# A change to a kernel

A Trainium2 kernel in raw Bass. Each change is traced through the code before it is run; then its result is given, and at the end why.

## The inputs

From the reference program:

~~~python
kernel_name = 'mk_adj_resnorm_d2_adj_r2_a765ba'
_drawn_inputs = setup_inputs
def setup_inputs(seed: int=0):
    np.random.seed(seed)
    _w = jnp.asarray
    def _rec_inputs():
        import jax
        import jax.numpy as jnp
        _gk = jax.random.key(seed)
        x = -0.0005207 + 1.001 * jax.random.normal(jax.random.fold_in(_gk, 1), (2048, 256), jnp.float32)
        _w = (1.0 + jnp.arange(2048, dtype=jnp.float32)) ** (-0.5)
        _w = _w / _w.mean()
        _pij = jnp.clip(0.00195312 * _w[:, None] * _w[None, :], 0.0, 1.0)
        _a = jax.random.uniform(jax.random.fold_in(_gk, 2), (2048, 2048)) < _pij
        adj = _a.astype(jnp.int32)
        return (x, adj)
    x, adj = _rec_inputs()
    def _L0_gnn_setup():
        import jax, jax.numpy as jnp
        import numpy as np
        HEAD_SIZE = 8
        QK_DIM = 256
        V_DIM = 256
        N = 2048
        ATT_DIM = QK_DIM // HEAD_SIZE
        SCALE = ATT_DIM ** (-0.5)
        NEG_FILL = jnp.float32(-9000000000000000.0)
        key = jax.random.key(seed)
        k1, k2, k3, k4 = jax.random.split(key, 4)
        x1 = jax.random.normal(k1, (N, QK_DIM), dtype=jnp.float32)
        x2 = jax.random.normal(k2, (N, QK_DIM), dtype=jnp.float32)
        v = jax.random.normal(k3, (N, V_DIM), dtype=jnp.float32)
        adj = jax.random.randint(k4, (N, N), 0, 2, dtype=jnp.int32)
        return {'x1': x1, 'x2': x2, 'v': v, 'adj': adj}
    _L0_gnn_all = _L0_gnn_setup()
    _L0_gnn_in = {k: v for k, v in _L0_gnn_all.items() if k in ('x2', 'v')}
    del _L0_gnn_all
    def _L1_gnn_setup():
        import jax, jax.numpy as jnp
        import numpy as np
        B, IN_F, OUT_F, H = (1024, 256, 256, 8)
        D = OUT_F // H
        key = jax.random.key(seed)
        ks = jax.random.split(key, 4)
        x = jax.random.normal(ks[0], (B, IN_F), dtype=jnp.float32)
        W_w = jax.random.normal(ks[1], (OUT_F, IN_F), dtype=jnp.float32) * (1.0 / np.sqrt(IN_F))
        W_b = jnp.zeros((OUT_F,), dtype=jnp.float32)
        a = jax.random.normal(ks[2], (2 * D, 1), dtype=jnp.float32) * 0.1
        adj = jax.random.randint(ks[3], (B, B), 0, 2, dtype=jnp.int32)
        return {'x': x, 'adj': adj, 'W_w': W_w, 'W_b': W_b, 'a': a}
    _L1_gnn_all = _L1_gnn_setup()
    _L1_gnn_in = {k: v for k, v in _L1_gnn_all.items() if k in ('W_w', 'W_b', 'a')}
    del _L1_gnn_all
    return {'x': x, 'adj': adj, 'L0_gnn_x2': _L0_gnn_in['x2'], 'L0_gnn_v': _L0_gnn_in['v'], 'L1_gnn_W_w': _L1_gnn_in['W_w'], 'L1_gnn_W_b': _L1_gnn_in['W_b'], 'L1_gnn_a': _L1_gnn_in['a']}
def setup_inputs(seed=0):
    import zlib
    import numpy as np
    out = dict(_drawn_inputs(seed))
    spreads = {'L1_gnn_W_b': (0.0, 0.1)}
    factors = {}
    for name, (base, spread) in spreads.items():
        noise = np.random.default_rng([zlib.crc32(name.encode()), seed]).standard_normal(out[name].shape)
        drawn = base * np.exp(spread * noise) if base else spread * noise
        out[name] = jnp.asarray(drawn.astype(out[name].dtype))
    for name, factor in factors.items():
        out[name] = (out[name] * factor).astype(out[name].dtype)
    return out
~~~

## The kernel

This version passes the check below. Parts that the changes do not touch are left out, as marked.

~~~python
from contextlib import ExitStack
import concourse.bass as bass
from concourse import mybir
F32 = mybir.dt.float32
BF16 = mybir.dt.bfloat16
I32 = mybir.dt.int32
I16 = mybir.dt.int16
ALU = mybir.AluOpType
ACT = mybir.ActivationFunctionType
AX_X = mybir.AxisListType.X
ts = bass.ts
P = 128
H = 8
SLOPE = 0.2
EPS = 1e-5
NEG0 = 9000000000000000.0
NEG1 = 1000000000.0
STEPS = (1 + 3 * H + 5, 1 + 5 * H + 8)
ELU_AT = 1 + 5 * H + 1
BIG = 2.0 ** 100
TINY = 1e-30
TOP = 8
RUN = 16
RING = (24, 44)
TURNED = 24
WEIGHTED = (3, 10)
PLACES_AHEAD = 64
CHUNKS = (16, 8, 6, 5, 5, 4, 4, 4, 4, 4, 3, 3, 3, 3, 3, 3)
SEGS = (16,) + (8,) * 2 + (4,) * 7 + (2,) * 6
BIG_TILE = 0
GROUPS = ((1,), (0,), (10, 11, 12, 13), (6, 7, 8, 9), (4, 5), (2, 3), (14, 15))
KEEP = (24, 0, 16, 16, 24, 24, 16)
BIG_GROUP = 1
REACH = (32, 128, 32, 32, 32, 32, 32)
RUN_ON = 10
AHEAD = 1.5
FORESIGHT = 0.1
V_FIRST = 15
LATER = {"rows": 2.0, "sign": 20.0, "norm": 0.5, ("gather", 0): 2.0, ("weigh", 0): -20.0, ("sums", 0): 2.0, ("turn", 0): 1.0, ("fill", 0): 5.0,
         "turn_pens": 0.5, "evac": 20.0, ("back", 1): 0.5, "elu": 1.0, "emit": 2.0}
class Steps:
    def __init__(self, eng, sem, base=0):
        self.eng, self.sem, self.base, self.n = eng, sem, base, 0
    def did(self, ins):
        ins.then_inc(self.sem, 1)
        self.n += 1
    def wait(self, but=0):
        if self.base + self.n - but > 0:
            self.eng.wait_ge(self.sem, self.base + self.n - but)
class Plan:
    def __init__(self):
        self.order = [t for g in GROUPS for t in g]
        self.k0, self.q0, self.C, self.c_first, self.first = [], [], [], {}, {}
        q = k = 0
        for g in GROUPS:
            self.k0.append(k)
            self.q0.append(q)
            c = 0
            for t in g:
                self.c_first[t], self.first[t] = c, q + c
                c += CHUNKS[t]
            self.C.append(c)
            q += c
            k += len(g)
        self.n_chunks = q
        self.batches, self.batch0, self.batch_of, self.reports = {}, {}, {}, []
        for layer in range(2):
            for g in range(len(GROUPS)):
                self.batch0[layer, g] = len(self.reports)
                ends = [self.c_first[t] + CHUNKS[t] for t in GROUPS[g]]
                pairs, c = [], 0
                while c < self.C[g]:
                    q = self.q0[g] + c
                    m = 2 if c + 1 < self.C[g] and q % RING[layer] != RING[layer] - 1 else 1
                    pairs.append((c, m))
                    for j in range(m):
                        self.batch_of[layer, q + j] = len(self.reports)
                    self.reports.append(layer == 0 or c % 8 == 6 or any(c < e <= c + m for e in ends))
                    c += m
                self.batches[layer, g] = pairs
        self.batch0[2, 0] = len(self.reports)
        self.pieces = {}
        i = 0
        for g in range(len(GROUPS)):
            self.pieces[g] = []
            for t in GROUPS[g]:
                for c in range(0, CHUNKS[t], 8):
                    self.pieces[g].append((self.order.index(t), i, c, min(8, CHUNKS[t] - c)))
                    i += 1
        self.n_pieces = i
        self.quads = {}
        for g in range(len(GROUPS)):
            quads, c = [], 0
            while c < self.C[g]:
                q = self.q0[g] + c
                m = min(4, self.C[g] - c, TURNED - q % TURNED)
                quads.append((q, m))
                c += m
            self.quads[g] = quads
        self.pens_at, at = [], 0
        for x in REACH:
            self.pens_at.append((at, at + P + 2 * x))
            at += 2 * P + 3 * x
        self.pens_width = at
        self.pen_turns = [[(0, 1)] if 2 * P + 3 * x <= 512 else [(0,), (1,)] for x in REACH]
    def reporting(self, b):
        return b + self.reports[b:].index(True)
    def reports_by(self, b):
        return sum(self.reports[:self.reporting(b) + 1])
    def weighed_into(self, b):
        n0 = self.batch0[1, 0]
        return b % WEIGHTED[0] if b < n0 else (b - n0) % WEIGHTED[1]
    def place_before(self, b):
        return max([i for i in range(b) if self.weighed_into(i) == self.weighed_into(b)], default=None)
    def behind(self, q):
        return sum(self.q0[g] + self.C[g] + RUN_ON <= q for g in range(len(GROUPS)))
    def pieces_by(self, g):
        return sum(len(self.pieces[i]) for i in range(g + 1))
    def group_of_k(self, k):
        return [g for g in range(len(GROUPS)) if self.k0[g] <= k][-1]
    def group_of_q(self, q):
        return [g for g in range(len(GROUPS)) if self.q0[g] <= q][-1]
    def tile_in_group(self, g, c):
        return [i for i, t in enumerate(GROUPS[g]) if self.c_first[t] <= c][-1]
    def found_by(self, q):
        g = self.group_of_q(q)
        if g == BIG_GROUP:
            return g + (q - self.q0[g]) // 4 + 1
        return g + 1 + (3 if g > BIG_GROUP else 0)
    def ended_in(self, layer, g, i):
        c0, m = self.batches[layer, g][i]
        return [self.k0[g] + j for j, t in enumerate(GROUPS[g]) if c0 < self.c_first[t] + CHUNKS[t] <= c0 + m]
class Order:
    def __init__(self):
        self.stages, self.last = {}, {}
    def put(self, engine, time, rank, stage, *after, lag=0.15, holds=None, frees=None):
        after = {a for a in after if a}
        rank += LATER.get(stage[:2], LATER.get(stage[0], 0.0))
        if stage[0] in self.last:
            after.add(self.last[stage[0]])
        self.last[stage[0]] = stage
        self.stages[stage] = (engine, time, rank, after, lag, holds, frees)
    def chains(self, followers):
        open_ends = {stage: len(followers.get(stage, [])) for stage in self.stages}
        done = [stage for stage, n in open_ends.items() if n == 0]
        chain = {}
        for stage in done:
            engine, time, _, after, lag, _, _ = self.stages[stage]
            chain[stage] = time + max((chain[f] + (0.0 if self.stages[f][0] == engine else lag) for f in followers.get(stage, [])), default=0.0)
            for a in after:
                open_ends[a] -= 1
                if open_ends[a] == 0:
                    done.append(a)
        return chain
    def flat(self):
        followers, missing, ready = {}, {}, {}
        for stage, (_, _, _, after, _, _, _) in self.stages.items():
# ... lines 158 to 165 left out
        for stage, n in missing.items():
# ... lines 167 to 169 left out
        def earliest(stage):
            holds = self.stages[stage][5]
            return max(ready[stage], free[holds]) if holds else ready[stage]
# ... lines 173 to 192 left out
def all_stages(plan):
    NG, NK, NQ = len(GROUPS), len(plan.order), plan.n_chunks
    o = Order()
    put = o.put
    parts_of = [4 if SEGS[t] > 4 else 2 for t in plan.order]
    where = [(layer, g, i) for layer in range(2) for g in range(NG) for i in range(len(plan.batches[layer, g]))]
    def last_rows(k):
        return ("rows", k, parts_of[k] - 1, parts_of[k])
    def piece(i):
        return [p for g in range(NG) for p in plan.pieces[g] if p[1] == i][0]
    def listed(q):
        g = plan.group_of_q(q)
        return ("find_big", (q - plan.q0[g]) // 4 * 4 + 3) if g == BIG_GROUP else ("find", g)
    def turned(layer, q):
        if layer:
            return ("choose", q)
        return [("copy_edges", a, m) for g in range(NG) for a, m in plan.quads[g] if a <= q < a + m][0]
    def last_pens(name, g):
        return (name, g, len(plan.pen_turns[g]) - 1)
    def scored(b):
        _, g, i = where[b]
        return ("score", 0, g, i // 2 * 2)
    def last_sums(layer, k):
        return ("sums",) + [w for w in where if w[0] == layer and k in plan.ended_in(*w)][0]
    def list_stages(g):
        n, k0, rank = len(GROUPS[g]), plan.k0[g], g - AHEAD
# ... lines 219 to 246 left out
                put("DVE", 0.62, rank, ("find_big", c), ("copy_big", c))
    def gather_stages(layer, g):
        for q in range(plan.q0[g], plan.q0[g] + plan.C[g]):
            after = [("weigh",) + where[plan.batch_of[layer, q - RING[layer]]]] if q >= RING[layer] else []
            if layer == 0:
                after += [listed(q), ("mean_v", 3) if q >= V_FIRST else None]
            else:
                after += [("store", NK - 1), ("weigh",) + where[len(where) // 2 - 1], ("back", 1, plan.behind(q) - 1) if plan.behind(q) else None]
            put("POOL", 1.25, 100 * layer + g, ("gather", layer, q), *after, lag=2.5)
    def edge_stages(layer, g):
        n, rank = layer * NG + g, 100 * layer + g
        early = rank - (1.3 if layer else 0.3)
        b0, nb = plan.batch0[layer, g], len(plan.batches[layer, g])
        last = ("weigh",) + where[b0 + nb - 1]
        if layer == 0:
            m, k0 = len(GROUPS[g]), plan.k0[g]
            put("POOL", 0.6 * m, rank - 0.5, ("left_1", g), ("x", g), ("queries", g - 2, len(plan.batches[0, g - 2]) - 1) if g >= 2 else None)
            put("POOL", 0.6 * m, rank - 0.5, ("left_2", g), ("left_1", g))
            for i, (c0, m) in enumerate(plan.batches[0, g]):
                put("PE", 0.36 * m, rank, ("queries", g, i), ("left_2", g), ("move", g), scored(b0 + i - 2) if b0 + i >= 2 else None)
            for i in range(0, nb, 2):
                some = plan.batches[0, g][i:i + 2]
                c = some[-1][0] + some[-1][1]
                put("DVE", 0.62 * sum(m for _, m in some) + 0.05, rank, ("score", 0, g, i), ("queries", g, i + len(some) - 1), ("gather", 0, plan.q0[g] + c - 1),
                    ("turn", 0, g - 2) if g >= 2 else None)
            scores = o.last["score"]
        else:
            put("DVE", 0.65, early, ("score", 1, g), ("add_src", g), ("gather", 1, (plan.q0[g] + plan.C[g] - 1) | 1), ("turn",) + divmod(n - 2, NG))
            scores = ("score", 1, g)
        for q, m in plan.quads[g] if layer == 0 else []:
            put("PE", 0.1 * m + 0.15, rank + 0.5, ("turn_edges", q, m), ("move", g), holds="pt")
            before = ("sums",) + where[plan.batch_of[0, q + m - 1 - TURNED]] if q + m > TURNED else None
            put("ACT", 0.13 * m + 0.1, rank + 0.5, ("copy_edges", q, m), ("turn_edges", q, m), before, frees="pt")
        one_before = bank_before(plan, n)
        put("PE", 0.7, early, ("turn", layer, g), scores, one_before and ("weigh",) + where[one_before - 1], listed(NQ - 1) if n == NG - 1 else None)
        put("DVE", 2.0 if g == BIG_GROUP else 1.4, early, ("scan", layer, g), ("turn", layer, g), last_pens("copy_pens", g), ("exp",) + divmod(n - 1, NG) if n else None)
        put("ACT", 0.35, early, ("exp", layer, g), ("scan", layer, g), ("back",) + divmod(n - 1, NG) if n else None)
        put("PE", 0.5, early, ("back", layer, g), ("exp", layer, g))
        for i, (c0, m) in enumerate(plan.batches[layer, g]):
            b = b0 + i
            had = plan.place_before(b)
            put("DVE", 0.34 * m, rank - 0.1, ("weigh", layer, g, i), ("back", layer, g), ("sums",) + where[plan.reporting(had)] if had is not None else None)
            firsts = [plan.k0[g] + j for j, t in enumerate(GROUPS[g]) if c0 <= plan.c_first[t] < c0 + m]
            for k in firsts:
                before = layer * NK + k - 2
                put("ACT", 0.3, rank - 0.5, ("diagonal", layer, k), ("filled", g), (("norm" if before < NK + 1 else "norm_a"), (before - 1) % NK) if before >= 1 else None)
                free = ("norm" if before < NK else "norm_a", before % NK) if before >= 0 else None
                put("PE", 0.6, rank - 0.2, ("fill", layer, k), ("diagonal", layer, k), ("copy_mean", layer), free)
            put("PE", 0.62 * m, rank - 0.1, ("sums", layer, g, i), ("weigh", layer, g, i), turned(layer, plan.q0[g] + c0 + m - 1), *[("fill", layer, k) for k in firsts])
    def tile_stages(layer, k, rank):
        end = last_sums(layer, k)
        if layer == 0:
            put("DVE", 1.2, rank - 0.2, ("norm", k), end, ("x", plan.group_of_k(k)), ("normed", k - 4) if k >= 4 else None)
            put("ACT", 1.0, rank - 0.3, ("spread_of", k), ("norm", k), ("project", k - 2) if k >= 2 else None)
            put("POOL", 1.1 if ends_layer(k) else 1.4, rank - 0.3, ("shift", k), ("spread_of", k))
            put("DVE" if ends_layer(k) else "ACT", 0.4 if ends_layer(k) else 0.65, rank - 0.3, ("normed", k), ("shift", k))
            bank = None if k == NK - 1 else "pt"
            put("PE", 0.75, rank - 0.2, ("turn_norm", k), ("normed", k), scored(len(plan.reports) // 2 - 1) if bank is None else None, holds=bank)
            put("ACT", 0.9, rank - 0.3, ("copy_norm", k), ("turn_norm", k), ("project", k - 2) if k >= 2 else None, frees=bank)
            put("PE", 1.7 if k < 8 else 2.25, rank - 0.2, ("project", k), ("copy_norm", k), None if bank is None else ("evac", k - 1) if k else ("copy_big", CHUNKS[BIG_TILE] - 1))
            put("ACT", 0.7, rank - 0.3, ("evac", k), ("project", k), ("store", k - 2) if k >= 2 else None)
            put("SP", 0.5, rank - 2, ("store", k), ("evac", k), lag=2.2)
            g = plan.group_of_k(k)
            if k == plan.k0[g] + len(GROUPS[g]) - 1:
                put("POOL", 0.7, rank - 0.3, ("spread", g), ("evac", k))
        else:
            put("DVE", 0.7, rank - 0.2, ("norm_a", k), end, ("emit", k - 4) if k >= 4 else ("normed", NK - 4 + k))
            put("ACT", 0.9, rank - 0.3, ("elu", k), ("norm_a", k), ("norm_b", k - 2) if k >= 2 else None)
            put("DVE", 1.05, rank - 0.2, ("norm_b", k), ("elu", k))
            put("ACT", 1.0, rank - 0.3, ("spread_of_b", k), ("norm_b", k))
            if k % 2:
                put("ACT", 0.5, rank - 0.3, ("guess", k // 2), ("spread_of_b", k))
                put("DVE", 0.8, rank - 0.3, ("refine", k // 2), ("guess", k // 2))
            put("ACT", 0.65, rank - 0.3, ("emit", k), ("refine", k // 2), ("out", k - 2) if k >= 2 else None)
            put("SP", 0.5, rank - 2, ("out", k), ("emit", k), lag=2.2)
# ... lines 322 to 354 left out
def ends_layer(k):
    return k >= len(CHUNKS) - len(GROUPS[-1])
def bank_of(n):
    return 1 if n >= len(GROUPS) - 1 and (n - len(GROUPS) + 1) % 2 == 0 else 0
def bank_before(plan, n):
    same = [i for i in range(n) if bank_of(i) == bank_of(n)]
    return plan.batch0[divmod(same[-1] + 1, len(GROUPS))] if same else 0
def general_pass(nc, block, x, xT, adj, kT, v, wT, w_b, a, out, sdT_dram, needed, out_stored, seen):
    N, C = x.shape
    D = C // H
    NT = N // P
    NB = N // 512
    SCALE = float(D) ** -0.5
    with ExitStack() as ctx:
        def sb(name, shape, dt=F32):
            return ctx.enter_context(nc.sbuf_tensor(name, shape, dt))
        def psum(name, shape):
            return ctx.enter_context(nc.psum_tensor(name, shape, F32))
        def sem(name):
            return ctx.enter_context(nc.semaphore(name))
# ... lines 375 to 382 left out
        fill = sb("fill", [P, N])
# ... lines 384 to 411 left out
        S = [{n: sem(f"{n}{layer}") for n in names} for layer in range(2)]
# ... lines 413 to 636 left out
def edge_pass(nc, block, x, adj, kv, w_nat, wT, w_b, a, out, table, needed, out_stored):
    seen = {}
    N, C = x.shape
    D = C // H
    NT = N // P
    D1 = D + 1
    CV = H * D1
    CG = CV + H
    CX = CG + H
    SCALE = float(D) ** -0.5
    plan = Plan()
    NG = len(GROUPS)
    MAXG = max(len(g) for g in GROUPS)
    MAXK = max(KEEP)
    M0 = TOP * SEGS[BIG_TILE] * 2
    with ExitStack() as ctx:
        def sb(name, shape, dt=F32):
            return ctx.enter_context(nc.sbuf_tensor(name, shape, dt))
        def psum(name, shape):
            return ctx.enter_context(nc.psum_tensor(name, shape, F32))
        def sem(name):
            return ctx.enter_context(nc.semaphore(name))
# ... lines 659 to 732 left out
        ring = sb("e_ring", [P, RING[0], C + CV])
# ... lines 734 to 742 left out
        weighted_0 = sb("e_weighted", [P, WEIGHTED[0], 2 * CV])
        left_flat = left[:].rearrange("p a b k c -> p (a b k c)")
        weighted = [weighted_0[:, i, :] for i in range(WEIGHTED[0])] + [left_flat[:, C + i * 2 * CV:C + (i + 1) * 2 * CV] for i in range(WEIGHTED[1] - WEIGHTED[0])]
        rden = sb("e_rden", [P, H])
        y = sb("e_y", [P, 4, C])
        below_zero = left[:, 0, 0, 0, :]
        elu = prod[:, 0, :].rearrange("p (i c) -> p i c", c=C)
# ... lines 750 to 769 left out
        softmax = [pc, pl]
        place_banks = [pl, pj]
        S = {}
        def s(name):
            if name not in S:
                S[name] = sem("e_" + name)
            return S[name]
# ... lines 777 to 783 left out
        for stage in stages:
# ... lines 785 to 787 left out
            elif stage[0] == "turn_src":
                turns_before[stage], src_turns_before[stage] = u, u_src
                u_src += 1
        def turn_bank_free(eng, stage):
            at_least(eng, "turns_copied", turns_before[stage])
            at_least(eng, "src_added", src_turns_before[stage])
        def edges_turned(q):
            return [turns_before[st] for st in turns_before if st[0] == "turn_edges" and st[1] <= q < st[1] + st[2]][0]
        def pens_turned(g):
            return turns_before["turn_pens", g, len(plan.pen_turns[g]) - 1]
        def sel(q):
            return sel_rows[:, q * P:(q + 1) * P]
        def landing(layer, q):
            return ring_loaded[q % RING[0] if layer == 0 else q % RING[1] // 2]
        def arrived(eng, layer, q):
            if layer == 0:
                eng.wait_ge(landing(0, q), 16 * (q // RING[0] + 1))
            else:
                before = len([i for i in range(plan.n_chunks) if i % RING[0] == q % RING[1] // 2])
                eng.wait_ge(landing(1, q), 16 * before + 32 * (q // RING[1] + 1))
        def at_least(eng, name, n):
            if n > 0:
                eng.wait_ge(s(name), n)
        def lens(g):
            return len(GROUPS[g]), plan.k0[g], plan.q0[g], plan.C[g]
        def pens_at(g, i):
            at = plan.pens_at[g][i]
            return at, at + P + (2 - i) * REACH[g]
        def width(g):
            return 3 if g == BIG_GROUP else KEEP[g] + 3
        def selection(layer, q, m):
            if layer and q < PLACES_AHEAD:
                return search[:, q:q + m, :]
            at = q - PLACES_AHEAD if layer else q % TURNED
            return sel_edges[:, at:at + m, :]
        def codes_in(ap):
            return ap.bitcast(I16).rearrange("p (n e) -> p n e", e=2)[:, :, 0]
        def upper(ap):
            return ap.bitcast(BF16).rearrange("p k (c e) -> p k c e", e=2)[:, :, :, 1]
        def norm_bank(k):
            return pq[1] if k == NT - 1 else pt
        def row_bank(k):
            return pq[0] if k == NT - 1 else pj
        def by_head(ap):
            return ap.rearrange("p (h d) -> p h d", d=D)
        @block.sync
        def _(sp):
            def load_adj(k):
                t = plan.order[k]
                if k >= 2:
                    sp.wait_ge(s("sgn_ready"), k - 1)
                sp.dma_start(adj_tile[:, k % 2, :], adj[t * P:(t + 1) * P, :]).then_inc(adj_loaded[k % 2], 16)
            def load_x(g):
                n, k0, _, _ = lens(g)
                t0 = GROUPS[g][0]
                sp.dma_start(xres[:, k0:k0 + n, :], x[t0 * P:(t0 + n) * P, :].rearrange("(t p) c -> p t c", p=P)).then_inc(x_loaded[g], 16)
# ... lines 844 to 880 left out
        def _(pool):
# ... lines 882 to 889 left out
            nc.gpsimd.affine_select(out=ident[:], in_=ident[:], compare_op=ALU.not_equal, fill=1.0, base=0,
                                    pattern=[[-1, P]], channel_multiplier=1).then_inc(s("const_ready"), 1)
            nc.gpsimd.iota(edge_at[:], pattern=[[P, 16]], base=0, channel_multiplier=1, allow_small_or_imprecise_dtypes=True).then_inc(s("const_ready"), 1)
            nc.gpsimd.iota(place_no[:], pattern=[[1, MAXK]], base=0, channel_multiplier=0, allow_small_or_imprecise_dtypes=True).then_inc(s("const_ready"), 1)
            nc.gpsimd.iota(row_no[:], pattern=[[1, P]], base=1, channel_multiplier=0, allow_small_or_imprecise_dtypes=True).then_inc(s("const_ready"), 1)
            nc.gpsimd.iota(sign_row[:, :, 1], pattern=[[0, NT]], base=1, channel_multiplier=1, allow_small_or_imprecise_dtypes=True).then_inc(s("const_ready"), 1)
            nc.gpsimd.iota(part_no[:], pattern=[[0, 1]], base=0, channel_multiplier=1, allow_small_or_imprecise_dtypes=True).then_inc(s("const_ready"), 1)
            for k, t in enumerate(plan.order):
                nc.gpsimd.memset(tile_base[:, k:k + 1], float(P * plan.c_first[t])).then_inc(s("const_ready"), 1)
# ... lines 899 to 904 left out
            nc.gpsimd.memset(a_diag[:], 0.0).then_inc(s("cleared"), 1)
            nc.gpsimd.memset(w_ext[:, :, 0:CV], 0.0).then_inc(s("cleared"), 1)
            nc.gpsimd.memset(b_row[:, 0:CV], 0.0).then_inc(s("cleared"), 1)
            pool.wait_ge(s("cleared"), 3)
            nc.gpsimd.memset(b_row[:, 0:CV].rearrange("p (h e) -> p h e", e=D1)[:, :, D:D1], 1.0).then_inc(s("cleared"), 1)
            nc.gpsimd.memset(eps[:], EPS).then_inc(s("const_ready"), 1)
            nc.gpsimd.memset(minus_half[:], -0.5).then_inc(s("const_ready"), 1)
            for k, t in enumerate(plan.order):
                nc.gpsimd.memset(caps[:, k:k + 1], float(P * CHUNKS[t]) + 0.75).then_inc(s("const_ready"), 1)
            for stage in stages:
                if stage[0] == "gather":
                    _, layer, q = stage
                    if q >= RING[layer]:
                        pool.wait_ge(s("weighted_ready"), plan.batch_of[layer, q - RING[layer]] + 1)
                    if layer == 0:
                        pool.wait_ge(s("found"), plan.found_by(q))
                        if q >= V_FIRST:
                            pool.wait_ge(s("mean_summed"), 1)
                    elif q == 0:
                        for i in range(2):
                            pool.wait_ge(table_stored[i], 16 * (NT // 2))
                        pool.wait_ge(s("weighted_ready"), plan.batch0[1, 0])
                    if layer and plan.behind(q) > plan.behind(q - 1):
                        pool.wait_ge(s("weight_turned"), NG + plan.behind(q))
                    nc.gpsimd.indirect_dma_start(out=rings[layer][:, q % RING[layer], :], out_offset=None, in_=kv if layer == 0 else table,
                                                 in_offset=bass.IndirectOffsetOnAxis(ap=col_i[:, q:q + 1], axis=0)).then_inc(landing(layer, q), 16)
                elif stage[0] == "left_1":
# ... lines 932 to 934 left out
                    if g >= 2:
                        pool.wait_ge(s("queries_moved"), plan.batch0[0, g - 1])
                    own.did(nc.gpsimd.tensor_tensor(left[:, g % 2, 0, 0:n, :], xres[:, k0:k0 + n, :], upper(xres[:, k0:k0 + n, :]), ALU.subtract))
                    own.wait()
# ... lines 939 to 968 left out
                elif stage[0] == "filled":
                    g = stage[1]
                    n, k0, _, _ = lens(g)
                    pool.wait_ge(s("sgn_ready"), k0 + n)
                    nc.gpsimd.tensor_scalar(filled[:, k0:k0 + n], signs[:, k0:k0 + n], 0.0, TINY, ALU.is_equal, ALU.max).then_inc(s("filled_ready"), 1)
                elif stage[0] == "flags":
                    g = stage[1]
# ... lines 976 to 986 left out
                elif stage[0] == "bad":
                    pool.wait_ge(s("mid_ready"), NG)
                    pool.wait_ge(s("kept_checked"), NG - 1)
                    pool.wait_ge(s("const_ready"), N_CONST)
                    own.wait()
# ... lines 992 to 998 left out
                    own.did(nc.gpsimd.tensor_scalar(bad[:, 2, :], found_n[:], 0.0, 0.0, ALU.is_equal, ALU.is_equal))
                    own.wait()
                    nc.gpsimd.tensor_scalar(bad[:, 1, :], end[:], 0.0, None, ALU.is_gt).then_inc(s("bad_ready"), 1)
                elif stage[0] == "spread":
                    g = stage[1]
                    n, k0, _, _ = lens(g)
                    pool.wait_ge(s("h_ready"), k0 + n)
                    some = [src_parts[:, i, k0:k0 + n, :] for i in range(3)]
                    own.did(nc.gpsimd.tensor_tensor(some[1], some[0], upper(some[0]), ALU.subtract))
                    own.wait()
                    nc.gpsimd.tensor_tensor(some[2], some[1], upper(some[1]), ALU.subtract).then_inc(s("src_parts_ready"), 1)
        @block.scalar
        def _(act):
            own = Steps(act, s("act_step"))
            nc.scalar.preload_act_table_set("natural_log_exp_and_others")
            for stage in stages:
# ... lines 1015 to 1019 left out
                elif stage[0] == "count":
# ... lines 1021 to 1024 left out
                    own.did(nc.scalar.activation(half[:, ks], signs[:, ks], ACT.Copy, bias=-0.25, scale=0.5))
                    nc.scalar.activation(middle[:, ks], signs[:, ks], ACT.Copy, bias=0.5, scale=0.5).then_inc(s("counted"), 1)
                elif stage[0] == "check":
                    g = stage[1]
                    n, k0, _, _ = lens(g)
                    K = KEEP[g]
# ... lines 1031 to 1052 left out
                elif stage[0] == "copy_pens":
                    g, i = stage[1:3]
                    CH = plan.C[g] * H
                    n = pens_at(g, plan.pen_turns[g][i][-1])[1] - pens_at(g, plan.pen_turns[g][i][0])[0]
                    at = pens_at(g, plan.pen_turns[g][i][0])[0]
                    act.wait_ge(s("edges_turned"), turns_before["turn_pens", g, i] + 1)
                    nc.scalar.copy(pens[0:CH, at:at + n], pt[0:CH, 0:n]).then_inc(s("turns_copied"), 1)
                elif stage[0] == "copy_edges":
                    _, q, m = stage
                    act.wait_ge(s("edges_turned"), turns_before["turn_edges", q, m] + 1)
                    if q + m > TURNED:
                        act.wait_ge(s("sums_done"), plan.reports_by(plan.batch_of[0, q + m - 1 - TURNED]))
                    nc.scalar.copy(selection(0, q, m).rearrange("p c r -> p (c r)"), pt[:, 0:m * P]).then_inc(s("turns_copied"), 1)
                elif stage[0] == "copy_w":
                    act.wait_ge(s("w_summed"), 1)
                    for k in range(2):
                        nc.scalar.copy(w_ext[:, k, CV:CX], pj[:, k * 2 * H:(k + 1) * 2 * H]).then_inc(s("w_ready"), 1)
                    nc.scalar.copy(b_row[:, CV:CX], pj[0:3, 4 * H:6 * H]).then_inc(s("w_ready"), 1)
                elif stage[0] == "copy_mean":
                    act.wait_ge(s("mean_summed"), stage[1] + 1)
                    at_least(act, "sums_read", stage[1] * NT)
                    nc.scalar.activation(mean_row[:], pj[:, 0:CV], ACT.Copy, scale=(1.0, 1.0 / N)[stage[1]]).then_inc(s("mean_ready"), 1)
                elif stage[0] == "exp":
                    _, layer, g = stage
                    n = layer * NG + g
                    CH = plan.C[g] * H
                    act.wait_ge(s("shifted_ready"), n + 1)
                    at_least(act, "weight_turned", n)
                    nc.scalar.activation(weight_t[0:CH, :], shifted[0:CH, :], ACT.Exp, scale=SCALE if layer == 0 else 1.0).then_inc(s("exp_ready"), 1)
                elif stage[0] == "spread_of":
                    k = stage[1]
                    one = slice(k % 4, k % 4 + 1)
                    act.wait_ge(s("z_ready"), k + 1)
# ... lines 1086 to 1100 left out
                elif stage[0] == "normed" and not ends_layer(stage[1]):
                    k = stage[1]
                    act.wait_ge(s("shift_ready"), k + 1)
                    nc.scalar.activation(xres[:, k, :], y[:, k % 4, :], ACT.Identity, bias=shift[:, k % 4:k % 4 + 1], scale=rstd[:, k % 4:k % 4 + 1]).then_inc(s("normed"), 1)
                elif stage[0] == "copy_norm":
                    k = stage[1]
# ... lines 1107 to 1110 left out
                    own.did(nc.scalar.activation(xts[k % 2][:, 0:P], norm_bank(k)[:, 0:P], ACT.Copy, accum_out=x_sums[:, 0, k:k + 1]))
                    nc.scalar.activation(xts[k % 2][:, P:C], norm_bank(k)[:, P:C], ACT.Copy, accum_out=x_sums[:, 1, k:k + 1]).then_inc(s("turns_copied"), 1)
                    own.wait()
                elif stage[0] == "evac":
# ... lines 1115 to 1144 left out
        def _(pe):
            for stage in stages:
# ... lines 1147 to 1155 left out
                elif stage[0] == "move":
                    g = stage[1]
                    n, k0, q0, C_g = lens(g)
                    W = width(g)
# ... lines 1160 to 1181 left out
                elif stage[0] == "turn_pens":
                    g, i = stage[1:3]
                    CH, X = plan.C[g] * H, REACH[g]
# ... lines 1185 to 1252 left out
                elif stage[0] == "turn":
                    _, layer, g = stage
                    n = layer * NG + g
                    CH = plan.C[g] * H
                    pe.wait_ge(s("scores_ready"), n + 1)
                    at_least(pe, "weighted_ready", bank_before(plan, n))
                    if n == NG - 1:
                        pe.wait_ge(s("list_read"), NG)
                    for j in range(3):
                        last = nc.tensor.transpose(softmax[bank_of(n)][0:CH, j * P:(j + 1) * P], score[:, n % 2, j:j + plan.C[g], :].rearrange("p c h -> p (c h)"), ident[:])
                    last.then_inc(s("scores_turned"), 1)
                elif stage[0] == "back":
                    _, layer, g = stage
                    n = layer * NG + g
                    CH = plan.C[g] * H
                    pe.wait_ge(s("exp_ready"), n + 1)
                    nc.tensor.transpose(softmax[bank_of(n)][:, 0:CH], weight_t[0:CH, :], ident[0:CH, 0:CH]).then_inc(s("weight_turned"), 1)
                elif stage[0] == "fill":
                    _, layer, k = stage
# ... lines 1272 to 1276 left out
                elif stage[0] == "sums":
# ... lines 1278 to 1281 left out
                    for j in range(m):
# ... lines 1283 to 1286 left out
                        t = plan.order[k]
                        final = c == plan.c_first[t] + CHUNKS[t] - 1
                        if j == 0:
                            pe.wait_ge(s("weighted_ready"), b + 1)
                        if layer == 0:
                            pe.wait_ge(s("turns_copied"), edges_turned(q) + 1)
                        else:
                            pe.wait_ge(s("chosen"), q + 1)
                        last = nc.tensor.matmul(po[n % 2][:, 0:CV], selection(layer, q, 1)[:, 0, :], weighted[plan.weighed_into(b)][:, j * CV:(j + 1) * CV], start=False, stop=final)
                    if plan.reports[b]:
                        last.then_inc(s("sums_done"), 1)
                elif stage[0] == "turn_norm":
                    k = stage[1]
                    pe.wait_ge(s("normed"), k + 1)
                    if k == NT - 1:
                        pe.wait_ge(s("queries_read"), plan.batch0[1, 0])
                    else:
                        turn_bank_free(pe, stage)
# ... lines 1305 to 1325 left out
        def _(dve):
            v = nc.vector
            st = Steps(dve, s("dve_step"))
            def with_x(k):
                return v.scalar_tensor_tensor(out=y[:, k % 4, :], in0=y[:, k % 4, :], scalar=1.0, in1=xres[:, k, :],
                                              op0=ALU.mult, op1=ALU.add, accum_out=total[:, k % 4:k % 4 + 1])
            def divide(n, k):
                t = plan.order[k]
                dve.wait_ge(s("sums_done"), plan.reports_by(plan.batch_of[n // NT, plan.first[t] + CHUNKS[t] - 1]))
                sums = po[n % 2][:, 0:CV].rearrange("p (h d) -> p h d", d=D1)
                st.did(v.reciprocal(rden[:], sums[:, :, D]))
                st.wait()
                v.tensor_tensor(by_head(y[:, k % 4, :]), sums[:, :, 0:D], rden[:].unsqueeze(2).to_broadcast([P, H, D]), ALU.mult).then_inc(s("sums_read"), 1)
                dve.wait_ge(s("sums_read"), n + 1)
# ... lines 1340 to 1342 left out
            for stage in stages:
# ... lines 1344 to 1408 left out
                elif stage[0] == "place":
                    g = stage[1]
                    n, k0, _, _ = lens(g)
                    K, W = width(g) - 3, width(g)
# ... lines 1413 to 1427 left out
                elif stage[0] == "pack":
                    g = stage[1]
                    n, k0, _, _ = lens(g)
                    K, W = width(g) - 3, width(g)
# ... lines 1432 to 1442 left out
                elif stage[0] == "find":
# ... lines 1444 to 1456 left out
                    else:
                        K, W = KEEP[g], width(g)
# ... lines 1459 to 1525 left out
                elif stage[0] == "scan":
                    _, layer, g = stage
                    n = layer * NG + g
                    CH, X = plan.C[g] * H, REACH[g]
# ... lines 1530 to 1541 left out
                    at_least(dve, "exp_ready", n)
                    v.tensor_tensor(shifted[0:CH, :], turned[0:CH, P:2 * P], run[0:CH, X:X + P], ALU.subtract).then_inc(s("shifted_ready"), 1)
                    dve.wait_ge(s("shifted_ready"), n + 1)
                elif stage[0] == "add_src":
# ... lines 1546 to 1549 left out
                elif stage[0] == "choose":
# ... lines 1551 to 1556 left out
                    elif q == PLACES_AHEAD:
                        dve.wait_ge(s("sums_done"), plan.batch0[1, 0])
                    v.tensor_scalar(selection(1, q, 1)[:, 0, :], row_no[:], row_of[:, q:q + 1], None, ALU.is_equal).then_inc(s("chosen"), 1)
                elif stage[0] == "weigh":
                    _, layer, g, i = stage
                    q0 = plan.q0[g]
                    n = layer * NG + g
# ... lines 1564 to 1566 left out
                    lo = C if layer == 0 else 0
                    dve.wait_ge(s("weight_turned"), n + 1)
                    had = plan.place_before(b)
                    if had is not None:
                        dve.wait_ge(s("sums_done"), plan.reports_by(had))
                    v.tensor_tensor(weighted[plan.weighed_into(b)][:, 0:m * CV].rearrange("p (c h d) -> p c h d", c=m, d=D1), rings[layer][:, at:at + m, lo:lo + CV].rearrange("p c (h d) -> p c h d", d=D1),
                                    softmax[bank_of(n)][:, c0 * H:(c0 + m) * H].rearrange("p (c h) -> p c h", h=H).unsqueeze(3).to_broadcast([P, m, H, D1]), ALU.mult).then_inc(s("weighted_ready"), 1)
                elif stage[0] == "norm":
                    k = stage[1]
# ... lines 1576 to 1624 left out
N_BELOW = 2
N_LIST = 26
N_CONST = 45
def resnorm_gnn(nc, x, xT, adj, kv, kT, v, w_nat, wT, w_b, a, out, table, sdT_dram):
    with nc.sbuf_tensor("needed", [1, 1], I32) as needed:
        with nc.semaphore("out_stored_even") as even, nc.semaphore("out_stored_odd") as odd:
            with nc.Block() as block:
                seen = edge_pass(nc, block, x, adj, kv, w_nat, wT, w_b, a, out, table, needed[:], [even, odd])
                general_pass(nc, block, x, xT, adj, kT, v, wT, w_b, a, out, sdT_dram, needed[:], [even, odd], seen)
def kernel(x, adj, L0_gnn_x2, L0_gnn_v, L1_gnn_W_w, L1_gnn_W_b, L1_gnn_a):
# ... lines 1635 to 1646 left out
    for name, arr in laid_out.items():
        arr = np.ascontiguousarray(arr)
        arrays[f"in_{name}"] = arr
        args.append(nc.dram_tensor(f"in_{name}", arr.shape, mybir.dt.from_np(arr.dtype), kind="ExternalInput").ap())
    N, C = x.shape
    args.append(nc.dram_tensor("out_0", x.shape, F32, kind="ExternalOutput").ap())
    args.append(nc.dram_tensor("table", (N, C + 2 * H), F32, kind="Internal").ap())
    args.append(nc.dram_tensor("sdT_dram", (H, N), F32, kind="Internal").ap())
# ... lines 1655 to 1657 left out
~~~

## The check

Each version is built for the chip and then run in the instruction-level simulator with its race detector on. The run must end, and the outputs must be finite and agree with the reference within bounds. A version can fail by a data race, a semaphore race, a deadlock, NaN or inf, wrong values, a read of memory that it has not written, or a refusal by the build. The simulator fills memory that was never written with NaN and refuses most reads of bytes that still belong to an earlier tile. The race detector takes semaphore waits and drains, with what follows from them, as order. Queue order serves between TensorE's matmuls and transposes, except in the row-tile case below; on another engine it does not order a compute instruction's write after an earlier compute instruction's read, whatever the distance. It also counts as data races, when nothing orders them, two engines on one PSUM bank and 32-partition quadrant, reads included; two matmuls from different row tiles of one tiling mode into one bank and quadrant; and two Pool instructions in which different Q7 cores both read or both write the same 16 partitions, the cores being counted from each operand's start partition. A wait on an engine's compute instruction covers its earlier compute instructions. Most reads of SBUF or PSUM bytes last written under another tensor's name are refused, padding included.

## Change 1, to the kernel above

~~~diff
--- before.py
+++ after.py
@@ -36,7 +36,7 @@
 AHEAD = 1.5
 FORESIGHT = 0.1
 V_FIRST = 15
-LATER = {"rows": 2.0, "sign": 20.0, "norm": 0.5, ("gather", 0): 2.0, ("weigh", 0): -20.0, ("sums", 0): 2.0, ("turn", 0): 1.0, ("fill", 0): 5.0,
+LATER = {"rows": 2.0, "sign": 20.0, "norm": 0.5, ("gather", 0): 2.0, ("weigh", 0): -20.0, "weigh_aside": -20.0, ("sums", 0): 2.0, ("turn", 0): 1.0, ("fill", 0): 5.0,
          "turn_pens": 0.5, "evac": 20.0, ("back", 1): 0.5, "elu": 1.0, "emit": 2.0}
 class Steps:
     def __init__(self, eng, sem, base=0):
@@ -79,6 +79,7 @@
                     c += m
                 self.batches[layer, g] = pairs
         self.batch0[2, 0] = len(self.reports)
+        self.where = [(layer, g, i) for layer in range(2) for g in range(len(GROUPS)) for i in range(len(self.batches[layer, g]))]
         self.pieces = {}
         i = 0
         for g in range(len(GROUPS)):
@@ -110,6 +111,11 @@
     def weighed_into(self, b):
         n0 = self.batch0[1, 0]
         return b % WEIGHTED[0] if b < n0 else (b - n0) % WEIGHTED[1]
+    def aside(self, b):
+        layer, g, i = self.where[b]
+        return layer == 0 and g < len(GROUPS) - 1 and i % 3 == 2
+    def weighed_by(self, b):
+        return sum(self.aside(i) == self.aside(b) for i in range(b + 1))
     def place_before(self, b):
         return max([i for i in range(b) if self.weighed_into(i) == self.weighed_into(b)], default=None)
     def behind(self, q):
@@ -200,6 +206,12 @@
         return ("rows", k, parts_of[k] - 1, parts_of[k])
     def piece(i):
         return [p for g in range(NG) for p in plan.pieces[g] if p[1] == i][0]
+    def weighed(b):
+        return ("weigh_aside" if plan.aside(b) else "weigh",) + where[b]
+    def all_weighed(b):
+        return [weighed(max(i for i in range(b) if plan.aside(i) == x)) for x in (False, True) if any(plan.aside(i) == x for i in range(b))]
+    def last_aside(g):
+        return weighed(max(i for i in range(plan.batch0[0, g + 1]) if plan.aside(i))) if g >= 0 else None
     def listed(q):
         g = plan.group_of_q(q)
         return ("find_big", (q - plan.q0[g]) // 4 * 4 + 3) if g == BIG_GROUP else ("find", g)
@@ -247,17 +259,16 @@
                 put("DVE", 0.62, rank, ("find_big", c), ("copy_big", c))
     def gather_stages(layer, g):
         for q in range(plan.q0[g], plan.q0[g] + plan.C[g]):
-            after = [("weigh",) + where[plan.batch_of[layer, q - RING[layer]]]] if q >= RING[layer] else []
+            after = [weighed(plan.batch_of[layer, q - RING[layer]])] if q >= RING[layer] else []
             if layer == 0:
                 after += [listed(q), ("mean_v", 3) if q >= V_FIRST else None]
             else:
-                after += [("store", NK - 1), ("weigh",) + where[len(where) // 2 - 1], ("back", 1, plan.behind(q) - 1) if plan.behind(q) else None]
+                after += [("store", NK - 1), *all_weighed(len(where) // 2), ("back", 1, plan.behind(q) - 1) if plan.behind(q) else None]
             put("POOL", 1.25, 100 * layer + g, ("gather", layer, q), *after, lag=2.5)
     def edge_stages(layer, g):
         n, rank = layer * NG + g, 100 * layer + g
         early = rank - (1.3 if layer else 0.3)
         b0, nb = plan.batch0[layer, g], len(plan.batches[layer, g])
-        last = ("weigh",) + where[b0 + nb - 1]
         if layer == 0:
             m, k0 = len(GROUPS[g]), plan.k0[g]
             put("POOL", 0.6 * m, rank - 0.5, ("left_1", g), ("x", g), ("queries", g - 2, len(plan.batches[0, g - 2]) - 1) if g >= 2 else None)
@@ -278,21 +289,26 @@
             before = ("sums",) + where[plan.batch_of[0, q + m - 1 - TURNED]] if q + m > TURNED else None
             put("ACT", 0.13 * m + 0.1, rank + 0.5, ("copy_edges", q, m), ("turn_edges", q, m), before, frees="pt")
         one_before = bank_before(plan, n)
-        put("PE", 0.7, early, ("turn", layer, g), scores, one_before and ("weigh",) + where[one_before - 1], listed(NQ - 1) if n == NG - 1 else None)
+        put("PE", 0.7, early, ("turn", layer, g), scores, *all_weighed(one_before), listed(NQ - 1) if n == NG - 1 else None)
         put("DVE", 2.0 if g == BIG_GROUP else 1.4, early, ("scan", layer, g), ("turn", layer, g), last_pens("copy_pens", g), ("exp",) + divmod(n - 1, NG) if n else None)
         put("ACT", 0.35, early, ("exp", layer, g), ("scan", layer, g), ("back",) + divmod(n - 1, NG) if n else None)
         put("PE", 0.5, early, ("back", layer, g), ("exp", layer, g))
         for i, (c0, m) in enumerate(plan.batches[layer, g]):
             b = b0 + i
             had = plan.place_before(b)
-            put("DVE", 0.34 * m, rank - 0.1, ("weigh", layer, g, i), ("back", layer, g), ("sums",) + where[plan.reporting(had)] if had is not None else None)
+            if layer == 0 and i == 2 and plan.aside(b):
+                put("ACT", 0.35, rank - 0.15, ("copy_weights", g), ("back", 0, g), last_aside(g - 1))
+            if plan.aside(b):
+                put("POOL", 0.62 * m, rank - 0.1, ("weigh_aside", layer, g, i), ("copy_weights", g), ("sums",) + where[plan.reporting(had)] if had is not None else None)
+            else:
+                put("DVE", 0.34 * m, rank - 0.1, ("weigh", layer, g, i), ("back", layer, g), ("sums",) + where[plan.reporting(had)] if had is not None else None)
             firsts = [plan.k0[g] + j for j, t in enumerate(GROUPS[g]) if c0 <= plan.c_first[t] < c0 + m]
             for k in firsts:
                 before = layer * NK + k - 2
                 put("ACT", 0.3, rank - 0.5, ("diagonal", layer, k), ("filled", g), (("norm" if before < NK + 1 else "norm_a"), (before - 1) % NK) if before >= 1 else None)
                 free = ("norm" if before < NK else "norm_a", before % NK) if before >= 0 else None
                 put("PE", 0.6, rank - 0.2, ("fill", layer, k), ("diagonal", layer, k), ("copy_mean", layer), free)
-            put("PE", 0.62 * m, rank - 0.1, ("sums", layer, g, i), ("weigh", layer, g, i), turned(layer, plan.q0[g] + c0 + m - 1), *[("fill", layer, k) for k in firsts])
+            put("PE", 0.62 * m, rank - 0.1, ("sums", layer, g, i), weighed(b), turned(layer, plan.q0[g] + c0 + m - 1), *[("fill", layer, k) for k in firsts])
     def tile_stages(layer, k, rank):
         end = last_sums(layer, k)
         if layer == 0:
@@ -743,6 +759,7 @@
         weighted_0 = sb("e_weighted", [P, WEIGHTED[0], 2 * CV])
         left_flat = left[:].rearrange("p a b k c -> p (a b k c)")
         weighted = [weighted_0[:, i, :] for i in range(WEIGHTED[0])] + [left_flat[:, C + i * 2 * CV:C + (i + 1) * 2 * CV] for i in range(WEIGHTED[1] - WEIGHTED[0])]
+        weights_0 = sb("e_weights_0", [P, P])
         rden = sb("e_rden", [P, H])
         y = sb("e_y", [P, 4, C])
         below_zero = left[:, 0, 0, 0, :]
@@ -808,6 +825,13 @@
         def at_least(eng, name, n):
             if n > 0:
                 eng.wait_ge(s(name), n)
+        def weighed_all(eng, b):
+            for x in (False, True):
+                some = [i for i in range(b) if plan.aside(i) == x]
+                if some:
+                    weighed_one(eng, some[-1])
+        def weighed_one(eng, b):
+            eng.wait_ge(s("weighed_aside" if plan.aside(b) else "weighted_ready"), plan.weighed_by(b))
         def lens(g):
             return len(GROUPS[g]), plan.k0[g], plan.q0[g], plan.C[g]
         def pens_at(g, i):
@@ -915,7 +939,7 @@
                 if stage[0] == "gather":
                     _, layer, q = stage
                     if q >= RING[layer]:
-                        pool.wait_ge(s("weighted_ready"), plan.batch_of[layer, q - RING[layer]] + 1)
+                        weighed_one(pool, plan.batch_of[layer, q - RING[layer]])
                     if layer == 0:
                         pool.wait_ge(s("found"), plan.found_by(q))
                         if q >= V_FIRST:
@@ -923,7 +947,7 @@
                     elif q == 0:
                         for i in range(2):
                             pool.wait_ge(table_stored[i], 16 * (NT // 2))
-                        pool.wait_ge(s("weighted_ready"), plan.batch0[1, 0])
+                        weighed_all(pool, plan.batch0[1, 0])
                     if layer and plan.behind(q) > plan.behind(q - 1):
                         pool.wait_ge(s("weight_turned"), NG + plan.behind(q))
                     nc.gpsimd.indirect_dma_start(out=rings[layer][:, q % RING[layer], :], out_offset=None, in_=kv if layer == 0 else table,
@@ -999,6 +1023,19 @@
                     own.did(nc.gpsimd.tensor_scalar(bad[:, 2, :], found_n[:], 0.0, 0.0, ALU.is_equal, ALU.is_equal))
                     own.wait()
                     nc.gpsimd.tensor_scalar(bad[:, 1, :], end[:], 0.0, None, ALU.is_gt).then_inc(s("bad_ready"), 1)
+                elif stage[0] == "weigh_aside":
+                    _, _, g, i = stage
+                    b = plan.batch0[0, g] + i
+                    c0, m = plan.batches[0, g][i]
+                    at = (plan.q0[g] + c0) % RING[0]
+                    pool.wait_ge(s("weights_copied"), g + 1)
+                    for j in range(m):
+                        arrived(pool, 0, plan.q0[g] + c0 + j)
+                    had = plan.place_before(b)
+                    if had is not None:
+                        pool.wait_ge(s("sums_done"), plan.reports_by(had))
+                    nc.gpsimd.tensor_tensor(weighted[plan.weighed_into(b)][:, 0:m * CV].rearrange("p (c h d) -> p c h d", c=m, d=D1), ring[:, at:at + m, C:C + CV].rearrange("p c (h d) -> p c h d", d=D1),
+                                            weights_0[:, c0 * H:(c0 + m) * H].rearrange("p (c h) -> p c h", h=H).unsqueeze(3).to_broadcast([P, m, H, D1]), ALU.mult).then_inc(s("weighed_aside"), 1)
                 elif stage[0] == "spread":
                     g = stage[1]
                     n, k0, _, _ = lens(g)
@@ -1079,6 +1116,13 @@
                     act.wait_ge(s("shifted_ready"), n + 1)
                     at_least(act, "weight_turned", n)
                     nc.scalar.activation(weight_t[0:CH, :], shifted[0:CH, :], ACT.Exp, scale=SCALE if layer == 0 else 1.0).then_inc(s("exp_ready"), 1)
+                elif stage[0] == "copy_weights":
+                    g = stage[1]
+                    CH = plan.C[g] * H
+                    act.wait_ge(s("weight_turned"), g + 1)
+                    if g:
+                        weighed_one(act, [b for b in range(plan.batch0[0, g]) if plan.aside(b)][-1])
+                    nc.scalar.activation(weights_0[:, 0:CH], softmax[bank_of(g)][:, 0:CH], ACT.Copy, scale=1.0).then_inc(s("weights_copied"), 1)
                 elif stage[0] == "spread_of":
                     k = stage[1]
                     one = slice(k % 4, k % 4 + 1)
@@ -1255,7 +1299,7 @@
                     n = layer * NG + g
                     CH = plan.C[g] * H
                     pe.wait_ge(s("scores_ready"), n + 1)
-                    at_least(pe, "weighted_ready", bank_before(plan, n))
+                    weighed_all(pe, bank_before(plan, n))
                     if n == NG - 1:
                         pe.wait_ge(s("list_read"), NG)
                     for j in range(3):
@@ -1287,7 +1331,7 @@
                         t = plan.order[k]
                         final = c == plan.c_first[t] + CHUNKS[t] - 1
                         if j == 0:
-                            pe.wait_ge(s("weighted_ready"), b + 1)
+                            weighed_one(pe, b)
                         if layer == 0:
                             pe.wait_ge(s("turns_copied"), edges_turned(q) + 1)
                         else:
~~~

### Trace

1. The hunks, in order.
- `LATER`: a rank offset for `"weigh_aside"`; stage order only.
- `Plan.where`, `aside`, `weighed_by`: layer-0 batches with `g < 6` and `i % 3 == 2` are marked aside, and each kind is counted separately.
- `weighed`, `all_weighed`, `last_aside`, `gather_stages`, `edge_stages`: planning dependencies; new stages `copy_weights` (ACT) and `weigh_aside` (POOL); `last` is dropped.
- `weights_0`: new SBUF tensor `[128, 128]` fp32.
- `weighed_all`, `weighed_one`: waits on `weighted_ready` or the new `weighed_aside`.
- Pool `gather`: both `weighted_ready` waits are replaced.
- Pool `weigh_aside`: reads `ring` and `weights_0`, writes `weighted[...]`, waits on `weights_copied`, `landing`, `sums_done`, increments `weighed_aside`.
- ScalarE `copy_weights`: reads PSUM `softmax[bank_of(g)]`, writes `weights_0`, increments `weights_copied`.
- TensorE `turn` and `sums`: waits go through the new helpers.

2. Numbers. `C` per group: tile 1 gives 8; tile 0 gives 16; 3+3+3+3 = 12; 4+4+4+4 = 16; 5+5 = 10; 6+5 = 11; 3+3 = 6. So `q0` = 0, 8, 24, 36, 52, 62, 73, and 79 chunks.
Layer 0, ring 24, a single where `q % 24 == 23`: group 0 has 4 pairs (b0–3), group 1 has 8 (b4–11), group 2 has 6 (b12–17), group 3 has 8 (b18–25), group 4 has 5 (b26–30). Group 5 has q 62, 64, 66, 68, 70 as pairs and 72 alone (b31–36). Group 6 has 3 pairs (b37–39). `batch0[1,0]` = 40.
Aside batches: b2; b6, b9; b14, b17; b20, b23; b28; b33, b36. That is 10 aside and 30 on VectorE.

3. Counts. Do the new waits match the increments? `weights_copied` rises once for each of g = 0..5, since every such group has an `i == 2`, so `g + 1` is met. `weighed_one(pe, 0)` waits `weighted_ready >= 1`, b2 waits `weighed_aside >= 1`, and b3 waits `weighted_ready >= 3` (b0, b1, b3). At b39 the wait is 30, and the first layer-1 batch waits 31. `weighed_all(pool, 40)` waits 30 and 10. Each semaphore has one incrementing engine. `sums_done` is untouched: all layer-0 batches report, so `reports_by(had)` = had + 1. The printed counts agree; other waits on `weighted_ready` may sit in lines left out.

4. Operands. `weights_0` takes 128 × 4 = 512 bytes per partition; the total cannot be formed. `CH` is at most 16 × 8 = 128 columns, which fits. Pool reads `ring` and `weights_0` and writes `weighted_0`, all SBUF and all from partition 0 over 128 partitions, so each Q7 core keeps its own 16. ScalarE may read PSUM. For g = 0, `copy_weights` writes columns 0:64 and b2 (c0 = 4, m = 2) reads 32:48 after `weights_copied >= 1`. For g = 5 it writes 0:88, and b36 (c0 = 10, m = 1) reads 80:88. Every read is covered under the same name.

5. Reuse of `weights_0` and `weighted`. The copy for g = 1 waits `weighed_aside >= 1` (b2), and for g = 5 it waits on b28, count 8, so the earlier Pool reads are finished. Slots are `b % 3`. b2 has `had = None`; b6 takes slot 0 after `sums_done >= 4`, the matmuls of b3. b5 on VectorE overwrites slot 2 after `sums_done >= 3`, and those matmuls waited `weighed_aside >= 1`. The slot chain holds across both engines.

6. The ring. Gather q = 28 reuses slot 4, read by b2, and waits `weighed_aside >= 1` on the Pool sequencer before the DMA is issued. The planning edge `weighed(...)` puts `weigh_aside` earlier in the list, so Pool does not wait on its own later instruction. How `flat` orders stages is partly left out.

7. Overwrite of the softmax bank. `turn` for n = 1 has `bank_of(1) = 0` and `bank_before` = `batch0[0,1]` = 4. It waits `weighted_ready >= 3` and `weighed_aside >= 1`; the second follows `weights_copied >= 1`, so the ScalarE read of `pc` precedes the transposes. For n = 7, `bank_of(7) = 0`, the previous user is n = 5, `bank_before` = 37, and b36 gives `weighed_aside >= 10`, after the last copy. TensorE against ScalarE is closed.

8. ScalarE against VectorE on the same bank. For g = 0..5, `bank_of(g) = 0`, so both read `pc`:
- ScalarE: `nc.scalar.activation(weights_0[:, 0:CH], softmax[bank_of(g)][:, 0:CH], ACT.Copy, ...)` after `act.wait_ge(s("weight_turned"), g + 1)`.
- VectorE: `softmax[bank_of(n)][:, c0 * H:(c0 + m) * H]` after `dve.wait_ge(s("weight_turned"), n + 1)`.

Both cover 128 partitions, all four quadrants, within the first 128 fp32 columns. The Trainium skill, page "PSUM — Partial Sum Buffer", states that two engines on one bank and quadrant collide, a ScalarE read with a VectorE read included, whatever the columns. The check counts this as a data race. Is either read ordered before the other?

9. Testing g = 0. `back` raises `weight_turned` to 1, which releases both engines.
Is the copy before `weigh` b0? The printed VectorE waits are `weight_turned` and `sums_done`, and b0 has `had = None`. No VectorE line waits on `weights_copied`, and the diff does not touch the VectorE block. Lines 1564–1566 are left out, but they predate that semaphore. An indirect order would need VectorE, before b0, to wait on a ScalarE instruction listed after `copy_weights`, or on another engine's instruction that follows the copy. The rank of `weigh` is −20.1 against −0.15 for the copy, and both become ready after `back`, so the plan sends b0 straight behind `back`.
Is b0 before the copy? For g = 0 the `if g:` wait is skipped, leaving only `weight_turned >= 1`. An indirect order would need an earlier ScalarE wait on `sums_done >= 1`. The printed one, in `copy_edges`, applies only when `q + m > 24`, at rank g + 0.5, behind the copy's −0.15. The planning edges of `copy_weights` are `back` and `last_aside(-1) = None`. So the read of `pc[:, 0:64]` by ScalarE and the read of `pc[:, 0:16]` by VectorE have no order between them.

10. Later trips. For g = 1 the copy adds `weighed_aside >= 1`, which concerns group 0 only; b4 waits `sums_done >= 2`, also group 0. For g = 5 the same holds with b28 and b31. In g = 0, b5-style chains do give order later: a VectorE batch whose slot predecessor is aside follows that group's copy. The first batches of each group have no such link, so the pair recurs six times.

11. Weighing. Counts, operands, coverage and buffer reuse close in steps 3 to 7. No wait cycle appears in the printed lines; a stale wait in omitted lines or an SBUF shortage of 512 bytes stays possible but is not shown. The unordered ScalarE and VectorE reads of `pc` depend on semaphores, not timing, and arise at the first group of layer 0, before any later fault. The forecast is a data race in the form of a PSUM bank conflict between `copy_weights` 0 and `weigh` b0.

Verdict before the run: it fails with a data race (chance of passing: 5 in 100).

### Result

The version failed with a data race.

~~~text
PsumBankConflict: PSUM bank conflict (core 0): DVE READ(e_pc) and the earlier Activation READ(e_pc) both use PSUM bank 7, partitions 0-31, and nothing orders them: the earlier instruction is Activation instruction #35 and engine DVE is only synchronized with Activation instructions through #31.
Prior Instruction I-1332 : ACT Activation wait:S[e_weight_turned]>=1 out=[dt.float32@e_weights_0_set:[[128, 128], [1, 64]]] in=[dt.float32@e_pc_set:[[512, 128], [1, 64]], 0, 1, 0] func=ActivationFunctionType.Copy  update:S[e_weights_copied]++1
Current Instruction I-4154 : DVE TensorTensor wait:S[e_weight_turned]>=1 out=[dt.float32@e_weighted_set:[[1584, 128], [1, 528]]] in=[dt.float32@e_ring_set+256:[[12480, 128], [520, 2], [1, 264]], dt.float32@e_pc_set:[[512, 128], [1, 16], [0, 33]]] op=AluOpType.mult  update:S[e_weighted_ready]++1
~~~

## Trying a fix

Steps 8 and 9 found this fault: Activation I-1332 is `copy_weights` 0, DVE I-4154 is `weigh` b0, both reading `e_pc` in bank 7. Each waits only for `weight_turned` >= 1. VectorE must wait for `weights_copied` >= g + 1, with a matching planning edge, in all six groups.

~~~diff
--- before.py
+++ after.py
@@ -294,13 +294,14 @@
         put("ACT", 0.35, early, ("exp", layer, g), ("scan", layer, g), ("back",) + divmod(n - 1, NG) if n else None)
         put("PE", 0.5, early, ("back", layer, g), ("exp", layer, g))
+        copied = ("copy_weights", g) if layer == 0 and g < NG - 1 else None
+        if copied:
+            put("ACT", 0.35, early, copied, ("back", 0, g), last_aside(g - 1))
         for i, (c0, m) in enumerate(plan.batches[layer, g]):
             b = b0 + i
             had = plan.place_before(b)
-            if layer == 0 and i == 2 and plan.aside(b):
-                put("ACT", 0.35, rank - 0.15, ("copy_weights", g), ("back", 0, g), last_aside(g - 1))
             if plan.aside(b):
                 put("POOL", 0.62 * m, rank - 0.1, ("weigh_aside", layer, g, i), ("copy_weights", g), ("sums",) + where[plan.reporting(had)] if had is not None else None)
             else:
-                put("DVE", 0.34 * m, rank - 0.1, ("weigh", layer, g, i), ("back", layer, g), ("sums",) + where[plan.reporting(had)] if had is not None else None)
+                put("DVE", 0.34 * m, rank - 0.1, ("weigh", layer, g, i), ("back", layer, g), copied, ("sums",) + where[plan.reporting(had)] if had is not None else None)
             firsts = [plan.k0[g] + j for j, t in enumerate(GROUPS[g]) if c0 <= plan.c_first[t] < c0 + m]
             for k in firsts:
@@ -1611,4 +1612,6 @@
                     lo = C if layer == 0 else 0
                     dve.wait_ge(s("weight_turned"), n + 1)
+                    if layer == 0 and g < NG - 1:
+                        dve.wait_ge(s("weights_copied"), g + 1)
                     had = plan.place_before(b)
                     if had is not None:
~~~

Each copy now ends before its group's VectorE reads of `pc`. The next copy follows them through `weighed_all`, `turn` and `back`. Counts 1 to 6 match six copies. The planning edge puts each copy ahead of its weighs and adds no printed cycle; no SBUF is added. The remaining risks are a stale `weighted_ready` wait in a left-out line, or the changed stage order exposing a missing dependency. Both look smaller than the case for passing. Chance of passing: 80 in 100.

The patched version passed the check.

The run confirms that the `weights_copied` wait with its planning edge ends the conflict and that no other fault shows; the patched version was not run on a chip. It cures the fault and gives up the overlap of the copy with VectorE's `weigh`. The copy's new rank was not tested alone. "Its group's VectorE reads of `pc`" is too wide: only the `weigh` reads wait; `scan`, likely a reader too, comes before the copy. No other printed place needs mending.

## Why change 1 failed

The rule: two engines may not use one PSUM bank and 32-partition quadrant without order, reads included. The check enforces it, and the Trainium skill, page "PSUM — Partial Sum Buffer", agrees. Before the change VectorE was the only printed reader of that bank between `back` and the next `turn`, and `turn` waited on `weighted_ready`. On a chip, by that page, overlapping ScalarE and VectorE reads raise `PSUM_COLLISION` (status 1004) and mostly return wrong data.

The trace in hindsight. The forecast was right, and steps 8 and 9 decided it. Step 2 is false in one sum: group 4 is tiles 4 and 5, whose `CHUNKS` are 5 and 4, so its `C` is 9, not 10. The last two `q0` are then 61 and 72 and the total is 78 chunks; group 5 has pairs at q 61, 63, 65, 67 and 69 and q 71 alone. The batch numbers b0–39 and all the counts built on them stay the same.

In step 9 the ranks −20.1 and −0.15 are right for g = 0, but "sends b0 straight behind `back`" rests on the left-out lines of `flat`, and the result does not test it. Step 9 also names too few indirect orders: a wait on an engine's compute instruction covers its earlier compute instructions, so a ScalarE wait on the increment of any VectorE compute instruction after b0 would serve as well as `sums_done >= 1`. Step 10 says "In g = 0, b5-style chains"; b5 belongs to group 1 (b4–11), and its slot predecessor b2 follows group 0's copy. Aside batches and slots both repeat every three batches, so no VectorE batch has an aside slot predecessor in its own group, and such a direct link never orders a group's reads behind that group's copy.

Steps 6 and 9 rested partly on left-out lines; for step 9 the message confirms that VectorE had no indirect order behind the copy. The run built, so the 512-byte space doubt is settled; the patched version shows no stale wait in the simulator.

To carry over. When a change adds an access to a PSUM bank on another engine, list every engine that touches that bank and quadrant in the same window and find the wait, direct or indirect, that orders each pair of accesses. A shared wait on the producer orders neither reader against the other.
